# A change to a kernel

A Trainium2 kernel in Tile for eight cores. Each change is traced through the code before it is run; then its result is given, and at the end why.

## The inputs

From the reference program:

~~~python
kernel_name = 'mk_conv_seq_d1_conv_nchw1024_6e6e71'
_drawn_inputs = setup_float32
def setup_float32(seed: int = 0):
    np.random.seed(seed)
    _w = jnp.asarray
    def _rec_inputs():
        import jax
        import jax.numpy as jnp
        _gk = jax.random.key(0)
        x = -0.000125 + 0.9999 * jax.random.normal(jax.random.fold_in(_gk, 1), (32, 1024, 32, 32), jnp.float32)
        return x
    x = _rec_inputs()
    def _L0_conv_setup():
        import jax, jax.numpy as jnp
        import numpy as np
        HPLANES = 256
        def _maxpool2(x):
            B, C, H, W = x.shape
            return x.reshape(B, C, H // 2, 2, W // 2, 2).max(axis=(3, 5))
        key = jax.random.key(0)
        ks = jax.random.split(key, 5)
        B, C, H, W = (32, 1024, 32, 32)
        hp = HPLANES
        std = 0.01
        return {'x': jax.random.normal(ks[0], (B, C, H, W), jnp.float32), 'theta_w': jax.random.normal(ks[1], (hp, C), jnp.float32) * std, 'theta_b': jnp.zeros((hp,), jnp.float32), 'phi_w': jax.random.normal(ks[2], (hp, C), jnp.float32) * std, 'phi_b': jnp.zeros((hp,), jnp.float32), 'g_w': jax.random.normal(ks[3], (hp, C), jnp.float32) * std, 'g_b': jnp.zeros((hp,), jnp.float32), 'z_w': jax.random.normal(ks[4], (C, hp), jnp.float32) * std, 'z_b': jnp.zeros((C,), jnp.float32)}
    _L0_conv_all = _L0_conv_setup()
    _L0_conv_in = {k: v for k, v in _L0_conv_all.items() if k in ('theta_w', 'theta_b', 'phi_w', 'phi_b', 'g_w', 'g_b', 'z_w', 'z_b', )}
    del _L0_conv_all
    return {
        "x": x,
        "L0_conv_theta_w": _L0_conv_in["theta_w"],
        "L0_conv_theta_b": _L0_conv_in["theta_b"],
        "L0_conv_phi_w": _L0_conv_in["phi_w"],
        "L0_conv_phi_b": _L0_conv_in["phi_b"],
        "L0_conv_g_w": _L0_conv_in["g_w"],
        "L0_conv_g_b": _L0_conv_in["g_b"],
        "L0_conv_z_w": _L0_conv_in["z_w"],
        "L0_conv_z_b": _L0_conv_in["z_b"],
    }
def setup_float32(seed=0):
    import zlib
    import numpy as np
    out = dict(_drawn_inputs(seed))
    spreads = {'L0_conv_theta_b': (0.0, 0.8),
     'L0_conv_phi_b': (0.0, 0.8),
     'L0_conv_g_b': (0.0, 0.467),
     'L0_conv_z_b': (0.0, 0.1)}
    factors = {'L0_conv_theta_w': 8.0, 'L0_conv_phi_w': 8.0}
    for name, (base, spread) in spreads.items():
        noise = np.random.default_rng([zlib.crc32(name.encode()), seed]).standard_normal(out[name].shape)
        drawn = base * np.exp(spread * noise) if base else spread * noise
        out[name] = jnp.asarray(drawn.astype(out[name].dtype))
    for name, factor in factors.items():
        out[name] = (out[name] * factor).astype(out[name].dtype)
    return out
def setup_inputs():
    return {k: jnp.asarray(v).astype(jnp.bfloat16) for k, v in setup_float32(0).items()}
~~~

## The kernel

This version passes the check below.

~~~python
from concourse import mybir, bass
from concourse.libnrt import PhysicalAddress, logical_to_physical_core_id
from concourse.kernels.custom_comms.operand import get_peer_info
from concourse.masks import make_identity
ET = mybir.EngineType
AF = mybir.ActivationFunctionType
ALU = mybir.AluOpType
AX = mybir.AxisListType
BF = mybir.dt.bfloat16
F32 = mybir.dt.float32
NSLOT = 5
NL = 4
P = 128
NJ = 8
def input_shard_spec():
    return {}
def nslots(r):
    return 2 if r == 0 else (5 if r <= 2 else 4)
def batch_of(r, s):
    if s == 4:
        return 29 + r
    return (4 * r + 28) % 32 + s
def out_order():
    first = [(0, 0, 0), (0, 0, 1)]
    for j in range(NL):
        first += [(r, 0, j) for r in range(1, 8)]
        if j == 1:
            first += [(0, 0, 2), (0, 0, 3)]
    rest = []
    for j in range(4, NJ):
        rest += [(r, 0, j) for r in (3, 4, 5, 6, 7, 0, 1, 2)]
    tail = []
    for r in range(8):
        n = (nslots(r) - 1) * NJ
        for i in range(n):
            pos = (i + 0.5) / n if r else 0.2 + 0.7 * (i + 0.5) / n
            tail.append((pos, r, 1 + i // NJ, i % NJ))
    return first, rest + [(r, s, j) for _, r, s, j in sorted(tail)]
def kernel(tc, ins, outs):
    nc = tc.nc
    out = outs[0]
    x = ins["x"]
    W = {k: ins["L0_conv_%s_w" % k] for k in ("theta", "phi", "g", "z")}
    B = {k: ins["L0_conv_%s_b" % k] for k in ("theta", "phi", "g", "z")}
    pid = nc.partition_id()
    with (
        tc.sbuf_pool(name="const", bufs=1) as cp,
        tc.sbuf_pool(name="xs", bufs=1) as xp_pool,
        tc.sbuf_pool(name="land", bufs=1) as lp,
        tc.sbuf_pool(name="work", bufs=2) as wk,
        tc.psum_pool(name="ps", bufs=2) as ps,
    ):
        land = {(r, l): lp.tile([P, 1024], BF, name="land_%d_%d" % (r, l)) for r in range(1, 8) for l in range(NL)}
        lands = [land[r, l][:] for r in range(1, 8) for l in range(NL)]
        ident = cp.tile([P, P], BF, name="ident")
        make_identity(nc, ident[:])
        xt = [xp_pool.tile([P, 8, 1024], BF, name="xt%d" % s) for s in range(NSLOT)]
        for s in (2, 3):
            nc.gpsimd.memset(xt[s][:].rearrange("p c n -> p (c n)").bitcast(mybir.dt.uint32), 0)
        engines = {ET.PE, ET.Activation, ET.DVE, ET.SP}
        with tc.manual_schedule(engines=engines):
            cur, advance = setup(tc, nc, ins, W, B, x, pid, cp, wk, ps, xt, ident)
        with tc.collective(replica_groups=[list(range(8))], shared_outs=lands, sems=8 * NL) as cc:
            first, rest = out_order()
            exchange(tc, nc, cc, x, out, xt, land, lands, first, True)
            with tc.manual_schedule(engines={ET.PE, ET.Activation, ET.DVE}):
                advance(cur)
            exchange(tc, nc, cc, x, out, xt, land, lands, rest, False)
def load(eng, x, xt, bidx, s, pieces):
    src = x[bass.ds(bidx, 1)].rearrange("b (k p) h w -> p (b k) (h w)", p=P)
    for c, n in pieces:
        eng.dma_start(out=xt[s][:, c : c + n, :], in_=src[:, c : c + n, :])
def setup(tc, nc, ins, W, B, x, pid, cp, wk, ps, xt, ident):
    brow = cp.tile([12, P], BF, name="brow")
    gbrow = cp.tile([1, 256], BF, name="gbrow")
    ones = cp.tile([1, P], BF, name="ones")
    warm = cp.tile([P, 512], BF, name="warm")
    nc.vector.memset(warm[:], 0.0)
    nc.vector.memset(ones[:], 1.0)
    stage = xt[4][:].rearrange("p c n -> p (c n)").rearrange("p (k t c) -> p k t c", k=4, t=2)
    for i, k in enumerate(("theta", "phi", "g")):
        nc.sync.dma_start(out=stage[:, i], in_=W[k].rearrange("(t p) c -> p t c", p=P))
    for i, n, k in ((0, 2, "theta"), (2, 2, "phi"), (4, 8, "z")):
        nc.scalar.dma_start(out=brow[i : i + n, :], in_=B[k].rearrange("(t p) -> t p", p=P))
    nc.scalar.dma_start(out=gbrow[:], in_=B["g"].rearrange("(o d) -> o d", o=1))
    base = (pid * 4 + 28) % 32
    load(nc.sync, x, xt, base, 0, ((0, 2), (2, 2), (4, 2), (6, 1), (7, 1)))
    nc.sync.dma_start(out=stage[:, 3].rearrange("p t (u d) -> p (t u) d", d=256), in_=W["z"].rearrange("(t p) d -> p t d", p=P))
    load(nc.sync, x, xt, base + 1, 1, ((0, 2), (2, 2), (4, 2), (6, 2)))
    def bank(tag, shape, dt=F32, name="b"):
        return ps.tile(shape, dt, tag=tag, name=name + "_" + tag, bufs={"mm": 3, "s": 2, "pt": 2, "kv": 1}[tag])
    def warm_up(n):
        for _ in range(n):
            wp = bank("mm", [P, 512], name="wp")
            nc.tensor.matmul(wp[:], warm[:, 0:P], warm[:], start=True, stop=True)
    wT = {k: cp.tile([P, 8, 256], BF, name="wT_" + k) for k in ("theta", "phi", "g")}
    zT = cp.tile([P, 2, 1024], BF, name="zT")
    def transpose_w(i, k, on):
        for h in range(2):
            tp = bank("pt" if h else "s", [P, 4, 256], BF, name="tp")
            for c in range(4):
                for t in range(2):
                    nc.tensor.transpose(tp[:, c, t * P : (t + 1) * P], stage[:, i, t, (4 * h + c) * P : (4 * h + c + 1) * P], ident[:])
            if on[h] == "v":
                nc.vector.tensor_copy(wT[k][:, 4 * h : 4 * h + 4], tp[:])
            else:
                nc.scalar.copy(wT[k][:, 4 * h : 4 * h + 4], tp[:])
    def transpose_z(t, on="v"):
        zn = stage[:, 3].rearrange("p t (u d) -> p (t u) d", d=256)
        tp = bank("mm", [P, 8, P], BF, name="tp")
        for u in range(8):
            nc.tensor.transpose(tp[:, u], zn[:, u, t * P : (t + 1) * P], ident[:])
        (nc.vector.tensor_copy if on == "v" else nc.scalar.copy)(zT[:, t].rearrange("p (u c) -> p u c", u=8), tp[:])
    warm_up(9)
    transpose_w(0, "theta", "va")
    warm_up(2)
    transpose_w(1, "phi", "va")
    bias = cp.tile([P, 12], F32, name="bias")
    tb = cp.tile([P, 2], F32, name="tb")
    bp = bank("kv", [P, 12], BF, name="bp")
    nc.tensor.transpose(bp[:], brow[:], ident[0:12, 0:12])
    nc.vector.tensor_copy(bias[:], bp[:])
    nc.vector.tensor_scalar(tb[:], bias[:, 0:2], 1.0 / 16.0, None, op0=ALU.mult)
    transpose_w(2, "g", "aa")
    warm_up(2)
    pb, zb = bias[:, 2:4], bias[:, 4:12]
    class Slot:
        def __init__(self, s):
            self.s, self.t = s, xt[s]
            self.row = wk.tile([P, 8, 512], BF, tag="row", name="row", bufs=1)
            self.xq = wk.tile([P, 8, 256], BF, tag="xq", name="xq")
            self.q = wk.tile([P, 2, 1024], BF, tag="q", name="q")
            self.kk = wk.tile([P, 2, 256], BF, tag="kk", name="kk")
            self.vT = wk.tile([P, 2, 256], BF, tag="vT", name="vT")
            self.qps = {}
        def pool(self, c, n):
            xv = self.t[:, c : c + n].rearrange("p c (h a w) -> p (c h) a w", a=2, w=32)
            rv = self.row[:, c : c + n].rearrange("p c (h w) -> p (c h) w", w=32)
            nc.vector.tensor_tensor(rv, xv[:, :, 0], xv[:, :, 1], op=ALU.max)
            pv = self.row[:, c : c + n].rearrange("p c (n a) -> p (c n) a", a=2)
            nc.vector.tensor_tensor(self.xq[:, c : c + n].rearrange("p c n -> p (c n)"), pv[:, :, 0], pv[:, :, 1], op=ALU.max)
        def q_mm(self, nh, d, cs):
            if (nh, d) not in self.qps:
                self.qps[nh, d] = bank("mm", [P, 512], name="q")
            for c in cs:
                nc.tensor.matmul(self.qps[nh, d][:], wT["theta"][:, c, d * P : (d + 1) * P], self.t[:, c, nh * 512 : (nh + 1) * 512], start=(c == 0), stop=(c == 7))
        def q_out(self, nh, d, on="a"):
            o, i = self.q[:, d, nh * 512 : (nh + 1) * 512], self.qps[nh, d][:]
            if on == "a":
                nc.scalar.activation(o, i, AF.Identity, bias=tb[:, d : d + 1], scale=1.0 / 16.0)
            else:
                nc.vector.tensor_scalar(o, i, 1.0 / 16.0, tb[:, d : d + 1], op0=ALU.mult, op1=ALU.add)
        def q_step(self, nh, d):
            self.q_mm(nh, d, range(8))
            self.q_out(nh, d)
        def qu_mm(self, u, cs):
            if cs[0] == 0:
                qb = bank("kv", [P, 2, 256], name="qu") if u else None
                self.qps[u] = [qb[:, d] if u else bank("mm", [P, 256], name="qu%d" % d)[:] for d in range(2)]
            for c in cs:
                for d in range(2):
                    nc.tensor.matmul(self.qps[u][d], wT["theta"][:, c, d * P : (d + 1) * P], self.t[:, c, u * 256 : (u + 1) * 256], start=(c == 0 and (u == 0 or d == 0)), stop=(c == 7), skip_group_check=True)
        def qu_out(self, u, on):
            for d in range(2):
                o, i = self.q[:, d, u * 256 : (u + 1) * 256], self.qps[u][d]
                if on[d] == "a":
                    nc.scalar.activation(o, i, AF.Identity, bias=tb[:, d : d + 1], scale=1.0 / 16.0)
                else:
                    nc.vector.tensor_scalar(o, i, 1.0 / 16.0, tb[:, d : d + 1], op0=ALU.mult, op1=ALU.add)
        def k_mm(self, cs, tags=("kv", "kv")):
            if cs[0] == 0:
                kp = bank("kv", [P, 2, 256], name="k")
                self.kp = [kp[:, 0], kp[:, 1] if tags[1] == "kv" else bank(tags[1], [P, 2, 256], name="k1")[:, 1]]
                self.k2 = tags[1] != "kv"
            for c in cs:
                for d in range(2):
                    nc.tensor.matmul(self.kp[d], wT["phi"][:, c, d * P : (d + 1) * P], self.xq[:, c], start=(c == 0 and (d == 0 or self.k2)), stop=(c == 7), skip_group_check=True)
        def k_out(self, on="aa"):
            for d in range(2):
                if on[d] == "a":
                    nc.scalar.activation(self.kk[:, d], self.kp[d], AF.Identity, bias=pb[:, d : d + 1], scale=1.0)
                else:
                    nc.vector.tensor_scalar(self.kk[:, d], self.kp[d], pb[:, d : d + 1], None, op0=ALU.add)
        def k_step(self):
            self.k_mm(range(8))
            self.k_out()
        def v_mm(self, cs, tag):
            if cs[0] == 0:
                self.vps = bank(tag, [P, 2, 256], name="v")
                for m in range(2):
                    nc.tensor.matmul(self.vps[:, m], ones[:], gbrow[:], start=(m == 0), stop=False, skip_group_check=True)
            for c in cs:
                for m in range(2):
                    nc.tensor.matmul(self.vps[:, m], self.xq[:, c, m * P : (m + 1) * P], wT["g"][:, c], start=False, stop=(c == 7), skip_group_check=True)
        def v_out(self):
            nc.scalar.copy(self.vT[:], self.vps[:])
        def v_step(self):
            self.v_mm(range(8), "kv")
            self.v_out()
        def scores(self, u):
            sp = bank("s", [P, 2, 256], name="sp")
            pe = wk.tile([P, 2, 256], BF, tag="pe", name="pe", bufs=3)
            st = wk.tile([P, 8], F32, tag="st", name="st", bufs=4)
            for i in range(2):
                n0 = (u * 2 + i) * P
                for d in range(2):
                    nc.tensor.matmul(sp[:, i], self.q[:, d, n0 : n0 + P], self.kk[:, d], start=(d == 0), stop=(d == 1), skip_group_check=True)
            nc.vector.tensor_reduce(st[:, 0:2], sp[:], axis=AX.X, op=ALU.max, negate=True)
            for i in range(2):
                nc.scalar.activation(pe[:, i], sp[:, i], AF.Exp, bias=st[:, i : i + 1], scale=1.0, accum_out=st[:, 2 + i : 3 + i])
            return pe, st
        def norm(self, st):
            nc.vector.reciprocal(st[:, 4:6], st[:, 2:4])
            dg = [wk.tile([P, P], BF, tag="dg", name="dg", bufs=4) for _ in range(2)]
            for i in range(2):
                nc.vector.tensor_scalar(dg[i][:], ident[:], st[:, 4 + i : 5 + i], None, op0=ALU.mult)
            return dg
        def p_T(self, u, pe, dg, pT, on):
            tp = bank("pt", [P, 2, 256], name="tp")
            for i in range(2):
                for m in range(2):
                    nc.tensor.matmul(tp[:, m, i * P : (i + 1) * P], pe[:, i, m * P : (m + 1) * P], dg[i][:], start=True, stop=True, skip_group_check=True)
            o = pT[:, :, (u % 2) * 256 : (u % 2) * 256 + 256]
            (nc.vector.tensor_copy if on == "v" else nc.scalar.copy)(o, tp[:])
        def vp(self, pT, on):
            vv = wk.tile([P, 2, 512], BF, tag="vv", name="vv", bufs=2)
            for d in range(2):
                vps = bank("pt", [P, 512], name="vp")
                for m in range(2):
                    nc.tensor.matmul(vps[:], self.vT[:, m, d * P : (d + 1) * P], pT[:, m], start=(m == 0), stop=(m == 1))
                (nc.vector.tensor_copy if on[d] == "v" else nc.scalar.copy)(vv[:, d], vps[:])
            return vv
        def z(self, nh, ct, vv, on):
            op = bank("mm", [P, 512], name="op")
            o = self.t[:, ct, nh * 512 : (nh + 1) * 512]
            for d in range(2):
                nc.tensor.matmul(op[:], zT[:, d, ct * P : (ct + 1) * P], vv[:, d], start=(d == 0), stop=(d == 1 and on == "v"))
            if on == "v":
                nc.vector.scalar_tensor_tensor(o, op[:], zb[:, ct : ct + 1], o, op0=ALU.add, op1=ALU.add)
            else:
                nc.tensor.matmul(op[:], ident[:], o, start=False, stop=True)
                nc.scalar.activation(o, op[:], AF.Identity, bias=zb[:, ct : ct + 1], scale=1.0)
        def unit(self, u, gaps, zgap):
            pe, st = self.scores(u)
            gaps.pop(0)()
            tp = [bank("pt", [P, 256], name="tp%d" % m) for m in range(2)]
            for i in range(2):
                nc.vector.reciprocal(st[:, 4 + i : 5 + i], st[:, 2 + i : 3 + i])
                dg = wk.tile([P, P], BF, tag="dg", name="dg", bufs=4)
                nc.vector.tensor_scalar(dg[:], ident[:], st[:, 4 + i : 5 + i], None, op0=ALU.mult)
                for m in range(2):
                    nc.tensor.matmul(tp[m][:, i * P : (i + 1) * P], pe[:, i, m * P : (m + 1) * P], dg[:], start=True, stop=True, skip_group_check=True)
            pT = wk.tile([P, 2, 512], BF, tag="pT", name="pT", bufs=2)
            nc.scalar.copy(pT[:, 0, 0:256], tp[0][:])
            nc.vector.tensor_copy(pT[:, 1, 0:256], tp[1][:])
            gaps.pop(0)()
            vv = wk.tile([P, 2, 512], BF, tag="vv", name="vv", bufs=2)
            for d in range(2):
                vps = bank("pt", [P, 256], name="vp")
                for m in range(2):
                    nc.tensor.matmul(vps[:], self.vT[:, m, d * P : (d + 1) * P], pT[:, m, 0:256], start=(m == 0), stop=(m == 1))
                (nc.vector.tensor_copy if d else nc.scalar.copy)(vv[:, d, 0:256], vps[:])
            gaps.pop(0)()
            for ct in range(8):
                op = bank("s" if ct % 3 == 2 else "mm", [P, 256], name="op")
                o = self.t[:, ct, u * 256 : (u + 1) * 256]
                for d in range(2):
                    nc.tensor.matmul(op[:], zT[:, d, ct * P : (ct + 1) * P], vv[:, d, 0:256], start=(d == 0), stop=(d == 1 and ct % 2 == 1))
                if ct % 2 == 0:
                    nc.tensor.matmul(op[:], ident[:], o, start=False, stop=True)
                    nc.scalar.activation(o, op[:], AF.Identity, bias=zb[:, ct : ct + 1], scale=1.0)
                else:
                    nc.vector.scalar_tensor_tensor(o, op[:], zb[:, ct : ct + 1], o, op0=ALU.add, op1=ALU.add)
                zgap()
        def back(self, nh, gap, zgap, zon):
            pT = wk.tile([P, 2, 512], BF, tag="pT", name="pT", bufs=2)
            a = [self.scores(2 * nh + i) for i in range(2)]
            gap()
            for i in range(2):
                dg = self.norm(a[i][1])
                self.p_T(i, a[i][0], dg, pT, "av"[i])
            gap()
            vv = self.vp(pT, "av")
            gap()
            for ct in range(8):
                self.z(nh, ct, vv, zon[ct])
                zgap()
    def popper(steps):
        def f():
            if steps:
                steps.pop(0)()
        return f
    cur = Slot(0)
    kt = ("kv", "pt")
    cur.pool(0, 2)
    cur.qu_mm(0, range(0, 2))
    cur.k_mm(range(0, 2), kt)
    cur.pool(2, 2)
    cur.qu_mm(0, range(2, 4))
    cur.v_mm(range(0, 1), "mm")
    cur.k_mm(range(2, 4), kt)
    cur.pool(4, 2)
    cur.qu_mm(0, range(4, 6))
    cur.v_mm(range(1, 3), "mm")
    cur.k_mm(range(4, 6), kt)
    cur.pool(6, 1)
    cur.pool(7, 1)
    cur.qu_mm(0, range(6, 8))
    cur.k_mm(range(6, 8), kt)
    cur.qu_out(0, "av")
    cur.k_out("va")
    transpose_z(0)
    def gap0():
        transpose_z(1)
        cur.v_mm(range(3, 8), "mm")
        cur.v_out()
        cur.qu_mm(1, range(0, 2))
    cur.unit(0, [gap0, lambda: None, lambda: cur.qu_mm(1, range(2, 4))], lambda: None)
    cur.qu_mm(1, range(4, 8))
    cur.qu_out(1, "aa")
    cur.unit(1, [lambda: cur.q_step(1, 0), lambda: cur.q_mm(1, 1, range(0, 4)), lambda: cur.q_mm(1, 1, range(4, 8))], lambda: None)
    cur.q_out(1, 1, "v")
    def advance(cur):
        for s in range(NSLOT):
            nxt = Slot(s + 1) if s + 1 < NSLOT else None
            pools, fill = [], []
            if nxt:
                pools = [lambda c=c: nxt.pool(c, 2) for c in range(0, 8, 2)]
                fill = [lambda d=d: nxt.q_step(0, d) for d in range(2)] + [nxt.k_step, nxt.v_step]
            if s > 0:
                qs = [lambda d=d: cur.q_step(1, d) for d in range(2)]
                cur.back(0, popper(qs), popper(pools), "vavavava")
            else:
                for f in pools:
                    f()
            cur.back(1, popper(fill), lambda: None, "vvavvavv")
            for f in fill:
                f()
            cur = nxt
    return cur, advance
def exchange(tc, nc, cc, x, out, xt, land, lands, order, first):
    def place(s, j):
        if s == 0 and j < 4:
            return slice((j % 2) * 4, (j % 2) * 4 + 4), slice((j // 2) * 256, (j // 2 + 1) * 256)
        return slice((j % 4) * 2, (j % 4) * 2 + 2), slice((j // 4) * 512, (j // 4) * 512 + 512)
    def parts(s, j):
        cs, ns = place(s, j)
        return [xt[s][:, c, ns] for c in range(cs.start, cs.stop)]
    def peer(arm, rank):
        lg = arm.logical - arm.logical % 8 + rank
        return PhysicalAddress.from_phys(logical_to_physical_core_id(lg, arm.node_id_4), node_id=arm.node_id_4)
    recv = {(r, l): cc.sems[(r - 1) * NL + l] for r in range(1, 8) for l in range(NL)}
    credit = cc.sems[7 * NL :]
    def give(arm, r, l):
        pi = get_peer_info(arm.pa, peer(arm, r))
        one = pi.peer_dma_mask & -pi.peer_dma_mask
        cc.remote_sem_update(credit[l], pid=pi.peer_pid, routing_id=pi.peer_routing_id, dma_engine_mask=one, release=[land[r, l][:]])
    for arm in tc.SwitchCoreId([ET.Pool, ET.SP], n=128):
        me = arm.logical % 8
        with tc.manual_schedule(engines={ET.SP, ET.Pool}):
            if me == 0:
                if first:
                    cc.wait_entry_barrier(synchronizes=lands)
                for r, l in () if first else [(r, l) for l in (2, 3) for r in range(1, 8)]:
                    give(arm, r, l)
                for r, s, j in order:
                    cs, ns = place(s, j)
                    ov = out[batch_of(r, s)].rearrange("(k p) h w -> p k (h w)", p=P)[:, cs, ns]
                    if r == 0 and s == 0 and j < 2:
                        w = 4 if j else 2
                        for h in range(0, 4, w):
                            nc.sync.dma_start(out=ov[:, h : h + w], in_=xt[s][:, cs.start + h : cs.start + h + w, ns])
                        continue
                    if r == 0:
                        nc.sync.dma_start(out=ov, in_=xt[s][:, cs, ns])
                        continue
                    g = s * NJ + j
                    l = g % NL
                    buf = land[r, l][:]
                    pa = peer(arm, r)
                    n = len(parts(s, j)) * bin(get_peer_info(pa, arm.pa).peer_dma_mask).count("1")
                    cc.wait_inc(recv[r, l], n, acquire=[buf])
                    nc.sync.dma_start(out=ov, in_=buf.rearrange("p (u n) -> p u n", u=len(parts(s, j))))
                    if first and j >= 2:
                        continue
                    if g + NL < nslots(r) * NJ:
                        give(arm, r, l)
            else:
                pi = get_peer_info(arm.pa, peer(arm, 0))
                for g in range(NL) if first else range(NL, nslots(me) * NJ):
                    s, j = g // NJ, g % NJ
                    l = g % NL
                    if g >= NL:
                        cc.wait_inc(credit[l], 1, block_collective=True)
                    ps_ = parts(s, j)
                    w = 1024 // len(ps_)
                    for u, part in enumerate(ps_):
                        cc.remote_dma(land[me, l][:, u * w : (u + 1) * w], part, remote_sem=recv[me, l], pid=pi.peer_pid, routing_id=pi.peer_routing_id, dma_engine_mask=pi.peer_dma_mask)
                    if first and g in (1, 3):
                        for s2 in range(2, 3) if g == 1 else range(3, nslots(me)):
                            load(nc.gpsimd, x, xt, batch_of(me, s2), s2, ((0, 4), (4, 4)))
~~~

## The check

Each version is built for the chip and then run in the instruction-level simulator with its race detector on. The run must end, and the outputs must be finite and agree with the reference within bounds. A version can fail by a data race, a semaphore race, a deadlock, NaN or inf, wrong values, a read of memory that it has not written, or a refusal by the build. The simulator fills memory that was never written with NaN and refuses most reads of bytes that still belong to an earlier tile. Tile gives a tile its slot at its first write; tiles of one tag take their slots in the order in which the code first writes them, while other ready work may be reordered; a deadlock over slots is found when the kernel is built.

## Change 1, to the kernel above

~~~diff
--- before.py
+++ after.py
@@ -330,11 +330,10 @@
             if s > 0:
                 qs = [lambda d=d: cur.q_step(1, d) for d in range(2)]
                 cur.back(0, popper(qs), popper(pools), "vavavava")
-            else:
-                for f in pools:
-                    f()
-            cur.back(1, popper(fill), lambda: None, "vvavvavv")
-            for f in fill:
+            n = len(fill) if s else 2
+            gaps, late = fill[:n], fill[n:]
+            cur.back(1, popper(gaps), popper(pools), "vvavvavv" if s else "vavavava")
+            for f in gaps + late:
                 f()
             cur = nxt
     return cur, advance
~~~

### Trace

1. The diff has one hunk, in `advance`.
 - The `else` branch, which ran all four pools of slot 1 before `back(1)` at s=0, is removed. It touches tags `row` and `xq`.
 - `n = len(fill) if s else 2` splits `fill` into `gaps` and `late`. It touches q_step, k_step and v_step, with PSUM tags `mm` and `kv`.
 - `back(1)` now takes `popper(gaps)`, `popper(pools)`, and at s=0 the string "vavavava".
 - The trailing loop runs over `gaps + late`. No shape, semaphore or tile is added.

2. Trip s=0. `nxt = Slot(1)`, there are four `pools`, and `fill` is [q_step(0,0), q_step(0,1), k_step, v_step]. With n=2, `gaps` holds the two q_steps and `late` holds k_step and v_step. `back` calls `gap()` three times: two q_steps, then nothing, since `f` tests `if steps`. `zgap()` is called eight times, so pools c=0,2,4,6 follow ct=0..3 and the last four calls do nothing. After that, `gaps + late` is evaluated on the emptied list, leaving k_step then v_step.

3. Does k_step read `xq` before it is written? `k_mm` reads `self.xq[:, c]` for c=0..7, and `v_mm` reads the same. All eight chunks are written by the four pools inside the z loop, before `late` runs. Had k_step stayed in the third gap, it would have preceded those pools; n=2 prevents that. The q_steps read only `self.t`, `wT["theta"]` and `tb`, none of which a pool writes.

4. Trip s=1. `fill` has four entries, n=4, and `late` is empty. `back(0, popper(qs), popper(pools), ...)` empties pools in its first four zgaps, before `back(1)` pops k_step in its third gap. `popper(pools)` in `back(1)` then holds an empty list. The trailing loop runs v_step. This is the old order exactly.

5. Trip s=4. `nxt` is None, both lists are empty and n=0, so both poppers do nothing. The lambdas close over `nxt`, and each is called in the trip that made it, before `cur = nxt`.

6. Can the moved pools meet a slot cycle? `row` has bufs=1. Slot 0's row was last read by `cur.pool(7, 1)` in setup, by the DVE, long before. `xq` has two bufs, and slot 1 takes the second. Slot 2's xq takes slot 0's, whose readers were slot 0's k_mm and v_mm. The pools use no PSUM, so a zgap holds no bank.

7. Can `mm` or `kv` lock? `mm` has 3 bufs: the q_steps take one each and `q_out` on ACT frees it; z takes one per ct and its own evacuation follows at once. `kv` has one buf: its previous tile is slot 0's qu, evacuated by `qu_out(1, "aa")` in setup. The k tile is read by k_out before v_mm first writes the next. Each release precedes the next request in program order.

8. Is "vavavava" valid in this half? It has eight letters for ct=0..7. For "a", `stop=(d == 1 and on == "v")` stays False, and the identity matmul on `o` closes the group with stop=True. ACT then reads PSUM and writes SBUF, which is legal there. For "v", the group closes at d=1 and the DVE adds `o`. Both give the same sum plus `zb`. PE reads `o` before ACT rewrites it through `op`, so that write is ordered by the data.

9. Do the pools touch bytes being rewritten or sent? They read `xt[1]`, while z at s=0 writes `xt[0]`. `xt[1]` is first overwritten by z in trip s=1, after the pools and q_steps that read it were issued; Tile tracks that write-after-read. Pool and Sync code is untouched, so sends, credits and receive counts stay as they were.

10. Is slot 1 complete at s=1? `scores(0)` and `scores(1)` need q half 0 (both d, from gaps), `kk` and `vT` (from `late`). Half 1 comes from `qs` before `back(1)`. Everything is present.

11. Weighing: no fault was met. The riskiest new access is slot 1's k_mm read of `xq`, now that the pools sit in z's gaps; `gaps, late = fill[:n], fill[n:]` with n=2 closes it. The forecast is a pass.

Verdict before the run: it passes the check (chance of passing: 95 in 100).

### Result

The version passed the check.

## Why change 1 passed

A near version read memory that it had not written, or went out of bounds:

~~~text
concourse.bass_interp.WorkerFailure: Worker process crashed during simulation: 1 (exit code 1), 2 (exit code 1), 3 (exit code 1), 4 (exit code 1), 5 (exit code 1), 6 (exit code 1), 7 (exit code 1), 8 (exit code 1)
Worker 1 raised RuntimeError: Attempt to read data for sbuf tensor xq_4463 (id: 68) accessed memory that's uninitialized
(The other workers' errors are in this exception's `raised`, and on stderr.)
~~~

From that version to this one:

~~~diff
--- before.py
+++ after.py
@@ -331,6 +331,8 @@
                 qs = [lambda d=d: cur.q_step(1, d) for d in range(2)]
                 cur.back(0, popper(qs), popper(pools), "vavavava")
-            cur.back(1, popper(fill), popper(pools), "vvavvavv" if s else "vavavava")
-            for f in fill:
+            n = len(fill) if s else 2
+            gaps, late = fill[:n], fill[n:]
+            cur.back(1, popper(gaps), popper(pools), "vvavvavv" if s else "vavavava")
+            for f in gaps + late:
                 f()
             cur = nxt
~~~

At s=0 `fill` is [q_step(0,0), q_step(0,1), k_step, v_step], and the change moves the four pools of slot 1 from before `back(1)` into its z loop. `back` calls `gap()` three times before that loop. `k_mm` reads `self.xq[:, c]` for c=0..7 and `v_mm` reads the same tile; the pools alone write it.

The line that keeps this right is `n = len(fill) if s else 2`. With n=2, `gaps` holds only the q_steps, the third gap is empty, and `zgap()` runs the pools c=0,2,4,6 after ct=0..3. `late` then runs k_step and v_step, when all eight chunks are written.

The near version passed `popper(fill)`, so its third gap popped k_step before the first zgap. Its message names an sbuf tensor `xq_4463` that is "uninitialized"; v_step still ran after the z loop, so the pair is slot 1's k_mm read against the pool writes that had not been issued. The two versions differ only in the split of `fill`.

For s>0 `back(0, ..., popper(pools), ...)` has emptied `pools` before `back(1)`, so n=len(fill) is safe there.

The rule comes from the code's order and the message: a tile's writer must be issued before its reader, because nothing else supplies those bytes.

On a chip. No chip run of this version is shown, and a pass in the simulator leaves that open.

The trace in hindsight. Step 3 decided it: k_step in the third gap would precede the pools, and the near version's message bears that out. One wording there is false: "read only `self.t`, `wT["theta"]` and `tb`". `q_out` also reads the PSUM tile `self.qps[nh, d]`; no pool writes that either, so the finding stands. Step 10 is also loose: `scores` reads `self.q` and `self.kk` but not `vT`, which is first needed by `vp` later in the same `back`; `late` has issued v_step by then, so that finding stands too. The recount agrees: three gaps, eight zgaps, four pools, two q_steps, then k_step and v_step. The result settles the doubts of steps 6 to 8 for the check: the build met no slot cycle over `row`, `xq`, `mm` or `kv`, and the "vavavava" path stayed within the check's bounds. No step rested on left-out lines.

To carry over. When producer steps are moved into a later callback of a routine, count how many consumer steps its earlier callbacks pop, and check that each popped reader's tile is already written in that trip, the first trip above all.
